# A change to a kernel

A Trainium2 kernel in raw Bass. Each change is traced through the code before it is run; then its result is given, and at the end why.

## The inputs

From the reference program:

~~~python
kernel_name = 'mk_xattn_ffn_d4_seqx_r8_94c0ba'
~~~

The reference program's inputs, by name, type and shape:

~~~text
x: float32 [32, 64, 128]
ctx_1024: float32 [32, 64, 128]
L0_xattn_ln1_g: float32 [128]
L0_xattn_ln1_b: float32 [128]
L0_xattn_ln2_g: float32 [128]
L0_xattn_ln2_b: float32 [128]
L0_xattn_Wq: float32 [128, 1024]
L0_xattn_Wkv: float32 [128, 2048]
L0_xattn_Wo: float32 [1024, 128]
L0_ffn_ln_gamma: float32 [128]
L0_ffn_ln_beta: float32 [128]
L0_ffn_fc1_q: int32 [128, 512]
L0_ffn_fc1_scales: float32 [1, 512]
L0_ffn_fc1_bias: float32 [512]
L0_ffn_fc2_q: int32 [512, 128]
L0_ffn_fc2_scales: float32 [4, 128]
L0_ffn_fc2_bias: float32 [128]
L1_xattn_Wq: float32 [128, 128]
L1_xattn_bq: float32 [128]
L1_xattn_Wk: float32 [128, 128]
L1_xattn_bk: float32 [128]
L1_xattn_Wv: float32 [128, 128]
L1_xattn_bv: float32 [128]
L1_xattn_Wo: float32 [128, 128]
L1_xattn_bo: float32 [128]
L1_ffn_w_r1: float32 [128, 32]
L1_ffn_b_r1: float32 [32]
L1_ffn_w_r2: float32 [32, 8]
L1_ffn_b_r2: float32 [8]
L1_ffn_w_h1: float32 [128, 32]
L1_ffn_b_h1: float32 [32]
L1_ffn_w_h2: float32 [32, 1]
L1_ffn_b_h2: float32 [1]
L1_ffn_expert_w1: float32 [8, 256, 64]
L1_ffn_expert_b1: float32 [8, 64]
L1_ffn_expert_w2: float32 [8, 64, 384]
L1_ffn_expert_b2: float32 [8, 384]
L1_ffn_w_s1: float32 [256, 64]
L1_ffn_b_s1: float32 [64]
L1_ffn_w_s2: float32 [64, 384]
L1_ffn_b_s2: float32 [384]
L1_ffn_shared_weight: float32 []
L1_ffn_w_f1: float32 [128, 256]
L1_ffn_b_f1: float32 [256]
L1_ffn_w_f2: float32 [256, 128]
L1_ffn_b_f2: float32 [128]
L1_ffn_integration_weight: float32 [128]
L1_ffn_mu: float32 [128]
L2_xattn_Wq: float32 [128, 128]
L2_xattn_bq: float32 [128]
L2_xattn_Wk: float32 [128, 128]
L2_xattn_bk: float32 [128]
L2_xattn_Wv: float32 [128, 128]
L2_xattn_bv: float32 [128]
L2_xattn_Wo: float32 [128, 128]
L2_xattn_bo: float32 [128]
L2_ffn_W_in: float32 [128, 512]
L2_ffn_b_in: float32 [512]
L2_ffn_W_out: float32 [512, 128]
L2_ffn_b_out: float32 [128]
L3_xattn_Wq: float32 [128, 128]
L3_xattn_bq: float32 [128]
L3_xattn_Wk: float32 [128, 128]
L3_xattn_bk: float32 [128]
L3_xattn_Wv: float32 [128, 128]
L3_xattn_bv: float32 [128]
L3_xattn_Wo: float32 [128, 128]
L3_xattn_bo: float32 [128]
L3_ffn_gate_w: float32 [8, 128]
L3_ffn_weight: float32 [8, 128, 128]
~~~

## The kernel

This version passes the check below. Parts that the changes do not touch are left out, as marked.

~~~python
from contextlib import ExitStack
import numpy as np
import concourse.bass as bass
from concourse import mybir
F32 = mybir.dt.float32
BF16 = mybir.dt.bfloat16
I32 = mybir.dt.int32
U32 = mybir.dt.uint32
ALU = mybir.AluOpType
ACT = mybir.ActivationFunctionType
AX = mybir.AxisListType
B, S, D = 32, 64, 128
P = 128
TILES = B * S // P
BANKS = 8
# ... lines 16 to 51 left out
        for fills, job, n, k in jobs:
# ... lines 53 to 57 left out
        self.at, self.banks, self.per_pair = {}, banks or {}, None
    def bank(self, job, t):
        b = self.banks[job]
        return b[t.n] if isinstance(b, dict) else b[t.n % 2]
    def before(self, job, t, more=0):
# ... lines 63 to 68 left out
    at, n = {}, 0
    for name, width in parts:
        at[name] = (n, width)
# ... lines 72 to 94 left out
def build(nc, A, out, stop=99):
    banks = Banks()
    ctx = ExitStack()
    with ctx:
        def sb(name, shape, dt=F32):
            return ctx.enter_context(nc.sbuf_tensor(name, shape, dt))
# ... lines 101 to 120 left out
        def col(table, at, name, i=0, n=1):
# ... lines 122 to 136 left out
        twiceb = sb("twiceb", [P, P], BF16)
        m1b = sb("m1b", [P, P], BF16)
        m23b = sb("m23b", [P, 2, 512], BF16)
# ... lines 140 to 175 left out
        psum = ctx.enter_context(nc.psum_tensor("psum", [P, BANKS, 512], F32))
        def ps(k, n=512, m=0):
            return psum[:, k, m:m + n]
        full = [sem(f"bank_full{k}") for k in range(BANKS)]
        free = [sem(f"bank_free{k}") for k in range(BANKS)]
        def fill(pe, plan, job, t):
            pe.wait_ge(free[plan.bank(job, t)], plan.before(job, t, 1))
# ... lines 183 to 207 left out
        def sp_load_be2(sp):
# ... lines 209 to 212 left out
            sel = A["const"][0:E, slice(CONST["sel"][0], CONST["sel"][0] + EC * P)].rearrange("e (c h k) -> e c h k", c=EC, h=2)
# ... lines 214 to 221 left out
        def sp_load_w1f(sp):
            def put(name, src, rows=slice(0, P), a=0, width=None):
# ... lines 224 to 235 left out
            low, high = slice(0, HE), slice(HE, P)
# ... lines 237 to 309 left out
        def dve_setup(dve):
            have(dve, "const")
            nc.vector.tensor_copy(identb[:, :], ident)
            for r in (slice(0, S), slice(S, P)):
                nc.vector.tensor_copy(twiceb[r, :].rearrange("p (b k) -> p b k", b=2), ident[r, r].unsqueeze(1).to_broadcast((S, 2, S)))
            nc.vector.tensor_copy(m1b[:, :], mat(const, CONST, "m1"))
            for n in range(2):
                m = nc.vector.tensor_copy(m23b[:, n, :].rearrange("p (h k) -> p h k", k=S),
# ... lines 318 to 505 left out
        FRONT_DVE = [("add2", 10), ("max0", 4), ("silu", 8), ("max1", 4), ("as", 9), ("own", 0), ("ctx", 1), ("add1", 8), ("again", 6), ("inv0", 4),
                     ("p", 9), ("add0", 5), ("inv1", 4), ("queries", 3), ("apply", 0), ("apply2", 10), ("turn0", 4), ("apply1", 8), ("ctx apply", 1),
                     ("att", 9), ("apply0", 5), ("again apply", 6), ("turn1", 4), ("q3", 3)]
        FRONT_POOL = [("root2", 10), ("own", 0), ("ctx", 1), ("root1", 8), ("again", 6), ("probs0", 4), ("root0", 5), ("probs1", 4), ("bias0", 6),
# ... lines 510 to 814 left out
        def largest(dve, t, b):
            filled(dve, a0, f"s{b}a", t)
            filled(dve, a0, f"s{b}b", t)
            nc.vector.tensor_reduce(negmax0[:, b, :], psum[:, 2 * b:2 * b + 2, :].rearrange("p a (g k) -> p (a g) k", g=4),
# ... lines 819 to 824 left out
        def front_dve(dve, kind, n_tile):
# ... lines 826 to 843 left out
            if kind == "own":
# ... lines 845 to 899 left out
        def probs(pool, t, b):
            pool.wait_ge(a0_rsum, t.times(2, b + 1))
            for half in range(2):
                g = slice(4 * half, 4 * half + 4)
                pool.tensor_tensor(p0[:, b, g, :], e0[:, b, g, :], rsum0[:, b, g].unsqueeze(2).to_broadcast((P, 4, P)),
                                   ALU.mult).then_inc(a0_probs, 1)
        def front_pool(pool, kind, n_tile):
# ... lines 907 to 909 left out
            if kind == "own":
# ... lines 911 to 960 left out
        def front_dve_run(dve):
            for step in range(FULL_STEPS):
# ... lines 963 to 965 left out
                if step == FIRST_SCORES:
                    first = ("own", "ctx", "max0", "max1", "inv0", "queries")
# ... lines 968 to 983 left out
        SIDE = {"A": slice(0, HE), "B": slice(HE, P)}
# ... lines 985 to 1060 left out
        DVE_END = [of_last("err"), ("own", 0), ("own", 1), ("apply", 0), ("apply", 1), ("own", 2), ("own", 3), of_last("clamp"), ("apply", 2),
                   ("apply", 3), ("own", 4), of_last("S"), ("apply", 4), of_last("U"), of_last("E"), of_last("P"), ("max", 0), ("s", 0), of_prev("G"),
                   ("max", 1), ("s", 1), ("own", 5), of_prev("Z"), of_last("G"), ("apply", 5), of_last("Z")]
        POOL_END = [("root", 0), ("root", 1), ("own", 0), ("own", 1), ("root", 2), ("root", 3), ("own", 2), ("own", 3), ("root", 4), ("own", 4), ("km", 0), ("km", 1),
                    ("km", 2), ("root", 5), ("own", 5), ("km", 3)]
# ... lines 1066 to 1070 left out
        ATT_DVE = [("own", 0), ("max", 4), ("tail", 8), ("add", 7), ("s", 4), ("rsum", 6), ("stats", 7), ("av", 6), ("apply", 0)]
        ATT_POOL = [("root", 0), ("km", 2), ("tail", 7), ("bias", 8), ("own", 1)]
# ... lines 1073 to 1089 left out
        def att_plain(order):
            return att_steps([(kind, lag) for kind, lag in order if kind not in ("lnt0", "own", "apply", "root")])
# ... lines 1092 to 1220 left out
        def w1(name, a=0, b=None, rows_=slice(0, P)):
# ... lines 1222 to 1234 left out
        def f1_pe(pe, x):
# ... lines 1236 to 1247 left out
            if kind == "L":
                k = start("lg")
                stored(pe, f1, "rh", t)
                for i in range(TC):
                    m = nc.tensor.matmul(ps(k, E, E * i), f1_rb[:, n, i * P:(i + 1) * P], w1("r2", rows_=slice(0, 32)), start=True, stop=True)
                m.then_inc(full[k], 1)
            if kind == "O":
                k = start("oh")
                pe.wait_ge(f1_onehot[n], nth(c, 1, 1))
                bank = psum[0:96, k, :].bitcast(BF16)
# ... lines 1258 to 1322 left out
        def f1_act(act, x):
# ... lines 1324 to 1328 left out
            if kind == "R":
                k = take("rh")
                nc.scalar.activation(f1_rb[:, n, :], psum[0:32, k, :], ACT.Gelu, bias=vec("b_r1")[0:32, :]).then_inc(free[k], 1)
# ... lines 1332 to 1334 left out
            if kind == "O":
                k = take("oh")
                nc.scalar.activation(f1_ohT[:, n, :], psum[0:96, k, :].bitcast(BF16)[:, 0:C1], ACT.Copy).then_inc(free[k], 1)
# ... lines 1338 to 1373 left out
            if kind == "F":
                k, r = take(f"hh{it}"), SIDE["B"]
                nc.scalar.activation(f1_bb[r, n, 0, :], psum[r, k, :], ACT.Gelu, bias=col(v1f, VECS, "b_h1")[r, :]).then_inc(free[k], 1)
# ... lines 1377 to 1387 left out
        def f1_dve(dve, x, chain):
# ... lines 1389 to 1478 left out
            if kind == "P":
                for i, parts in ((slice(0, 1), "s"), (slice(1, 3), "AB")):
# ... lines 1481 to 1551 left out
        pool_parts.append(f1_pool_run)
        pe_parts.append(f1_pe_run)
        act_parts.append(f1_act_run)
        dve_parts.append(f1_dve_run)
        def f1_over(eng):
            for c in range(N1 - 2, N1):
                stored(eng, f1, "xo", At(c))
        def sp_load_later(sp):
            f1_over(sp)
            for name, dst, src in LATER:
                sp.dma_start(dst, src).then_inc(loaded[name], 16)
        sp_parts.append(sp_load_later)
        HALF = H2 // 2
        QUAD = H2 // 4
        used["n"] = ARENA - (2 * 2 * HALF * 18 + HALF + QUAD)
        Vx = carve(2 * 2 * HALF * 18).rearrange("p (u g c) -> p u g c", u=2, c=18)
        head8 = carve(HALF)
        head4 = carve(QUAD)
        a_cleared, a_half, a_built = sem("a_cleared"), sem("a_half"), sem("a_built")
        v3 = w0[:, NW3F + 8:NW3F + 8 + B * S]
        km3 = [x.rearrange("p (i b h k) -> p i b h k", i=TC, b=2, h=QUAD) for x in (
            sclA[:, :, :].rearrange("p h d -> p (h d)"), prjB[:, :, :].rearrange("p h d -> p (h d)"), ctx_tok[:, :], w1f[:, 0:B * S])]
        bk3 = sb("bk3", [P, QUAD])
        v3_built = sem("v3_built")
        ahead = {}
        last_tiles = {}
        def form_keys(pe, plan, job, at, c):
            k = plan.bank(job, at)
            fill(pe, plan, job, at)
            nc.tensor.matmul(ps(k), wgt(3, "k"), cT[:, c * C1:(c + 1) * C1], start=True, stop=True).then_inc(full[k], 1)
        def form_values(pe, plan, job, at, c):
            k = plan.bank(job, at)
            fill(pe, plan, job, at)
            for i in range(TC):
                for b in range(2):
                    for r in range(2):
                        w = wgt(3, "v").rearrange("p (g q c) -> p g q c", q=2, c=DH2)[:, :, r, :]
                        x = cT[:, c * C1 + i * P + b * S:c * C1 + i * P + (b + 1) * S]
                        m = nc.tensor.matmul(psum[r * S:(r + 1) * S, k, i * P + b * S:i * P + (b + 1) * S], x, w, start=True, stop=True)
            m.then_inc(full[k], 1)
        def keep_keys(act, c, pieces=range(4)):
            plan, job, at = ahead["K", c]
            k = plan.bank(job, at)
            filled(act, plan, job, at)
            if c == 0:
                act.wait_ge(a_half, 3)
            for h in pieces:
                m = nc.scalar.activation(km3[c][:, :, :, h, :], ps(k).rearrange("p (i b k) -> p i b k", i=TC, b=2), ACT.Identity,
                                         bias=bk3[:, h:h + 1], scale=head4[:, h:h + 1])
                if h == QUAD - 1:
                    m.then_inc(free[k], 1)
        def keep_values(act, c):
            plan, job, at = ahead["V", c]
            k = plan.bank(job, at)
            filled(act, plan, job, at)
            nc.scalar.activation(v3[:, c * C1:(c + 1) * C1], ps(k), ACT.Copy).then_inc(free[k], 1)
        def kept(eng, what, t):
            stored(eng, *ahead[what, t.n // TC])
        def attention(n, before, bias, own=None):
            late = own is not None
            a = f1 if late else a3
            if late:
                before = Tail(a, own, job="lnt0", norm=normF)
            tail = Tail(a, bias, norm=normA if late else normE)
            used["n"] = 10 * C1 if late else 21 * C1
            km = carve(2 * 2 * QUAD * S).rearrange("p (u b h k) -> p u b h k", u=2, b=2, h=QUAD)
            qT2 = carve(2 * P).rearrange("p (u q) -> p u q", u=2)
            e2 = carve(2 * H2 * S).rearrange("p (u h k) -> p u h k", u=2, h=H2)
            pT2 = carve(2 * HALF * P).rearrange("p (u g q) -> p u g q", u=2, g=HALF)
            o2 = carve(2 * D).rearrange("p (u d) -> p u d", u=2)
            oT2 = carve(P)
            rs2 = carve(2 * H2).rearrange("p (u h) -> p u h", u=2)
            max2 = carve(2 * H2).rearrange("p (u h) -> p u h", u=2)
            kT2 = carve(2 * P).rearrange("p (u k) -> p u k", u=2) if late else None
            assert used["n"] <= (24 * C1 if late else ARENA - (2 * 2 * HALF * 18 + HALF + QUAD)), used
            spread, maxed, exped, inverted = (sem(f"a{n}_{x}") for x in ("spread", "max", "exp", "rsum"))
            def on_pe(pe, kind, n_tile):
                t = At(n_tile)
                if (kind, n, n_tile) in ATT_CLOCK:
                    fill(pe, a, kind, t)
                    keep_clock(pe, a.bank(kind, t), ATT_CLOCK[kind, n, n_tile])
                if kind == "s":
                    u = t.n % 2
                    for i in (0, 2, 1, 3):
                        r = slice(i // 2 * S, (i // 2 + 1) * S)
                        fill(pe, a, f"s{i}", t)
                        nc.tensor.matmul(ps(a.bank(f"s{i}", t), QUAD * S), twiceb[r, :], m23b[r, n - 2, 0:QUAD * S], start=True, stop=False)
                    stored(pe, a, "qk", t)
                    if n == 3:
                        kept(pe, "K", t)
                    else:
                        pe.wait_ge(spread, t.times(1, 1))
                    keys = km3[t.n // TC][:, t.n % TC, :, :, :] if n == 3 else km[:, u, :, :, :]
                    for i in range(4):
                        r, k = slice(i * 32, (i + 1) * 32), a.bank(f"s{i}", t)
                        for b in range(2):
                            m = nc.tensor.matmul(psum[b * S:(b + 1) * S, k, 0:QUAD * S], qT2[r, u, b * S:(b + 1) * S],
                                                 keys[r, b, :, :].rearrange("p h k -> p (h k)"), start=False, stop=True)
                        m.then_inc(full[k], 1)
                if kind == "K":
                    form_keys(pe, a, "K", t, t.n)
                if kind == "V":
                    form_values(pe, a, "V", t, t.n)
                if kind == "lnt":
                    tail.turn(pe, t)
                if kind == "v":
                    k = a.bank("v", t)
                    fill(pe, a, "v", t)
                    for b in range(2):
                        for r in range(2):
                            w = wgt(n, "v").rearrange("p (g q c) -> p g q c", q=2, c=DH2)[:, :, r, :]
                            m = nc.tensor.matmul(psum[r * S:(r + 1) * S, k, b * S:(b + 1) * S], cT[:, t.n * P + b * S:t.n * P + (b + 1) * S],
                                                 w, start=True, stop=True)
                    m.then_inc(full[k], 1)
                if kind == "ot":
                    k = a.bank("ot", t)
                    fill(pe, a, "ot", t)
                    stored(pe, a, "av", t)
                    nc.tensor.transpose(ps(k, P), o2[:, t.n % 2, :], ident).then_inc(full[k], 1)
                if kind == "t":
                    pe.wait_ge(exped, t.times(1, 1))
                    for i in (1, 0):
                        k = a.bank(f"t{i}", t)
                        fill(pe, a, f"t{i}", t)
                        for j in range(4):
                            h = i * HALF + 2 * j
                            m = nc.tensor.transpose(ps(k, P, j * P), e2[:, t.n % 2, h:h + 2, :].rearrange("p h k -> p (h k)"), ident)
                        m.then_inc(full[k], 1)
                if kind == "out":
                    k = a.bank("out", t)
                    fill(pe, a, "out", t)
                    stored(pe, a, "ot", t)
                    nc.tensor.matmul(ps(k, D), oT2, wgt(n, "o"), start=True, stop=True).then_inc(full[k], 1)
                if kind == "av":
                    u, k = t.n % 2, a.bank("av", t)
                    fill(pe, a, "av", t)
                    if n == 3:
                        pe.wait_ge(v3_built, t.n + 1)
                    else:
                        stored(pe, a, "v", t)
                    for i in range(2):
                        stored(pe, a, f"t{i}", t)
                    for g in range(HALF):
                        for b in range(2):
                            m = nc.tensor.matmul(psum[b * S:(b + 1) * S, k, g * 18:(g + 1) * 18], pT2[:, u, g, b * S:(b + 1) * S],
                                                 Vx[:, u, b * HALF + g, :], start=True, stop=True)
                    m.then_inc(full[k], 1)
                if kind == "qk":
                    k = a.bank("qk", t)
                    if t.n == 0:
                        have(pe, "cT")
                    fill(pe, a, "qk", t)
                    if n == 2:
                        nc.tensor.matmul(ps(k, P, P), wgt(n, "k"), cols(cT, t), start=True, stop=True)
                    lnT_of(pe, before, t)
                    nc.tensor.matmul(ps(k, P), wgt(n, "q"), cols(lnT, t), start=True, stop=True).then_inc(full[k], 1)
                if kind == "lnt0":
                    before.turn(pe, t)
            def on_act(act, kind, n_tile):
                t = At(n_tile)
                if kind == "exp table":
                    act.preload_act_table(ACT.Exp)
                if kind == "lnt":
                    tail.store(act, t)
                if kind == "Kh":
                    keep_keys(act, t.n // QUAD, [t.n % QUAD])
                if kind == "v":
                    u = t.n % 2
                    if n == 3:
                        kept(act, "V", t)
                        x, done = cols(v3, t), v3_built
                    else:
                        filled(act, a, "v", t)
                        x, done = ps(a.bank("v", t), D), free[a.bank("v", t)]
                    if t.n == 0 and n == 2:
                        act.wait_ge(a_built, 2)
                    if t.n >= 2:
                        filled(act, a, "av", t - 2)
                    for r in range(2):
                        rows_ = slice(r * S, (r + 1) * S)
                        m = nc.scalar.activation(Vx[rows_, u, :, r * 9:r * 9 + DH2], x[rows_, :].rearrange("p (g c) -> p g c", c=DH2), ACT.Copy)
                    m.then_inc(done, 1)
                if kind == "ot":
                    k = a.bank("ot", t)
                    filled(act, a, "ot", t)
                    nc.scalar.activation(oT2, ps(k, P), ACT.Copy).then_inc(free[k], 1)
                if kind == "t":
                    u = t.n % 2
                    for i in (1, 0):
                        k = a.bank(f"t{i}", t)
                        filled(act, a, f"t{i}", t)
                        nc.scalar.activation(pT2[:, u, 4 * i:4 * i + 4, :], ps(k), ACT.Copy).then_inc(free[k], 1)
                if kind == "qk":
                    u, k = t.n % 2, a.bank("qk", t)
                    filled(act, a, "qk", t)
                    if t.n >= 2:
                        filled(act, a, "s3", t - 2)
                    if n == 2:
                        nc.scalar.activation(kT2[:, u, :], ps(k, P, P), ACT.Identity, bias=vec("a2_bk"))
                    nc.scalar.activation(qT2[:, u, :], ps(k, P), ACT.Identity, bias=bqs[:, n - 1:n], scale=DH2 ** -0.5).then_inc(free[k], 1)
                if kind == "lnt0":
                    before.store(act, t)
                if kind == "s":
                    for i in range(4):
                        stored(act, a, f"s{i}", t)
                    nc.scalar.activation(e2[:, t.n % 2, :, :], e2[:, t.n % 2, :, :], ACT.Exp).then_inc(exped, 1)
            def on_dve(dve, kind, n_tile):
                t = At(n_tile)
                if kind == "own":
                    if t.n % TC == 0:
                        stored(dve, f1, "xo", At(t.n // TC))
                    before.norm.stats(dve, xt(t), t, before.base)
                if kind == "max":
                    u = t.n % 2
                    for i in range(4):
                        filled(dve, a, f"s{i}", t)
                    s = psum[:, 0:4, 0:QUAD * S].rearrange("p a (h k) -> p a h k", k=S)
                    nc.vector.tensor_reduce(max2[:, u, :], s, AX.X, ALU.max).then_inc(maxed, 1)
                if kind == "tail":
                    tail.apply(dve, t)
                if kind == "add":
                    tail.add(dve, t, stats=False)
                if kind == "s":
                    u = t.n % 2
                    if t.n >= 2:
                        filled(dve, a, "t0", t - 2)
                    dve.wait_ge(maxed, t.times(1, 1))
                    nc.vector.tensor_tensor(e2[:, u, :, :].rearrange("p (a h) k -> p a h k", h=QUAD), psum[:, 0:4, 0:QUAD * S].rearrange("p a (h k) -> p a h k", k=S),
                                            max2[:, u, :].rearrange("p (a h) -> p a h", h=QUAD).unsqueeze(3).to_broadcast((P, 4, QUAD, S)), ALU.subtract) \
# ... lines 1781 to 1804 left out
            def on_pool(pool, kind, n_tile):
# ... lines 1806 to 1808 left out
                if kind == "km":
# ... lines 1810 to 1815 left out
                    pool.tensor_tensor(km[:, u, :, :, :], kT2[:, u, :].rearrange("p (b k) -> p b k", b=2).unsqueeze(2).to_broadcast((P, 2, QUAD, S)),
                                       head4.unsqueeze(1).unsqueeze(3).to_broadcast((P, 2, QUAD, S)), ALU.mult).then_inc(spread, 1)
# ... lines 1818 to 1821 left out
                if kind == "own":
                    before.add_bias(pool, t)
            def pool_clear(pool):
                pool.wait_ge(f1_derived_ready, 2)
                pool.wait_ge(crow_ready, 2)
                pool.memset(Vx.rearrange("p u g c -> p (u g c)"), 0.0).then_inc(a_cleared, 1)
            def dve_build(dve):
                dve.wait_ge(a_cleared, 1)
                head = mat(const, CONST, "head")
                nc.vector.tensor_tensor(head8, head[:, 0:HALF], head[:, HALF:H2], ALU.add).then_inc(a_half, 1)
                dve.wait_ge(a_half, 1)
                nc.vector.tensor_tensor(head4, head8[:, 0:QUAD], head8[:, QUAD:HALF], ALU.add).then_inc(a_half, 1)
                dve.wait_ge(a_half, 2)
                nc.vector.tensor_scalar(bk3[:, :], head4, vec("a3_bk"), None, ALU.mult).then_inc(a_half, 1)
                nc.vector.tensor_copy(Vx.rearrange("p u g (r c) -> p (u g) r c", c=9)[:, :, :, DH2],
                                      mat(const, CONST, "half").unsqueeze(1).to_broadcast((P, 4 * HALF, 2))).then_inc(a_built, 2)
# ... lines 1838 to 1854 left out
        tail_a2 = attention(2, None, [mat(rows, ROWS, "f2_bo")], own=[crow[:, 0, :]])
# ... lines 1856 to 1948 left out
        def f2_dve_first(dve):
            def link(m):
                f2_link(dve, m)
            def top(name, plan, job, done):
                k = plan.bank(job, T0)
                filled(dve, plan, job, T0)
                nc.vector.tensor_reduce(sm(name)[0:1, :], psum[0:1, k, 0:P], AX.X, ALU.max).then_inc(done, 1)
# ... lines 1956 to 1993 left out
        def largest_row(pe, name, plan, job, own):
            k = plan.bank(job, T0)
            fill(pe, plan, job, T0)
            pe.wait_ge(own, 1)
            nc.tensor.transpose(psum[0:1, k, 0:P], sm(name), ident).then_inc(full[k], 1)
# ... lines 1999 to 2134 left out
        def f3_act(act, kind, n):
            if kind == "f3 tanh":
                act.wait_ge(f3_gap, n + 1)
                nc.scalar.activation(tanh3[:, slice(*G3[n])], gap3[:, slice(*G3[n])], ACT.Tanh, scale=0.5).then_inc(f3_tanh, 1)
# ... lines 2139 to 2155 left out
        def f3_dve(dve, kind, n, count):
# ... lines 2157 to 2160 left out
            if kind == "f3 top":
                a, b = G3[n]
                r, n_ = slice(a, b), b - a
# ... lines 2164 to 2181 left out
            if kind == "f3 weights":
                r, n_ = slice(*G3[n]), G3[n][1] - G3[n][0]
# ... lines 2184 to 2381 left out
~~~

## The check

Each version is built for the chip and then run in the instruction-level simulator with its race detector on. The run must end, and the outputs must be finite and agree with the reference within bounds. A version can fail by a data race, a semaphore race, a deadlock, NaN or inf, wrong values, a read of memory that it has not written, or a refusal by the build. The simulator fills memory that was never written with NaN and refuses most reads of bytes that still belong to an earlier tile.

## Change 1, to the kernel above

~~~diff
--- before.py
+++ after.py
@@ -1632,10 +1632,14 @@
                     keep_clock(pe, a.bank(kind, t), ATT_CLOCK[kind, n, n_tile])
                 if kind == "s":
                     u = t.n % 2
-                    for i in (0, 2, 1, 3):
-                        r = slice(i // 2 * S, (i // 2 + 1) * S)
-                        fill(pe, a, f"s{i}", t)
-                        nc.tensor.matmul(ps(a.bank(f"s{i}", t), QUAD * S), twiceb[r, :], m23b[r, n - 2, 0:QUAD * S], start=True, stop=False)
+                    for own in range(2):
+                        for i in ((1, 0, 3, 2) if own else range(4)):
+                            r, job = slice(i * 32, (i + 1) * 32), f"s{i ^ own}"
+                            if not own:
+                                fill(pe, a, job, t)
+                            for b in range(2):
+                                nc.tensor.matmul(psum[b * S:(b + 1) * S, a.bank(job, t), 0:QUAD * S], twiceb[r, b * S:(b + 1) * S],
+                                                 m23b[r, n - 2, 0:QUAD * S], start=not own, stop=False)
                     stored(pe, a, "qk", t)
                     if n == 3:
                         kept(pe, "K", t)
~~~

### Trace

1. The diff has one hunk, in `on_pe`, kind `"s"`. Four mask matmuls with K=64, M=128, N=256 become sixteen with K=32, M=64, N=256. They touch banks `s0` to `s3`, `twiceb`, `m23b`, and the `free` waits inside `fill`. The score matmuls, `full` increments and later waits stay as they were.

2. Are the values the same? `twiceb[r, :]` holds an identity twice, side by side, in each half of 64 rows. The old `s0` received `m23b` rows 0-63 in both halves of the output. Now `own=0, i=0` gives `s0` rows 0-31 with zeros in the other 32 outputs, and `own=1, i=1` adds rows 32-63. For `s1`, `i=1` then `i=0` give the same union. `s2` takes rows 64-95 then 96-127, and `s3` takes 96-127 then 64-95. Each bank ends with the half that the old code put there.

3. Are the jobs right? With `own=1` the order (1, 0, 3, 2) XOR 1 names `s0, s1, s2, s3`. With `own=0` the order is also `s0` to `s3`. Each bank gets two contributions per `b`, so no bank is missed or counted twice.

4. Could `start` erase something? For `b=0` the first matmul clears quadrants 0 and 1 of the bank, and for `b=1` it clears quadrants 2 and 3. The Trainium skill's PSUM page limits the clear to one bank and the quadrants written. The second pass has `start=False` and adds, as do the scores with `start=False, stop=True`. All 256 columns of all four quadrants have been started by then.

5. Is a wait lost? `fill(pe, a, job, t)` runs under `if not own` for all four jobs, before the first write to each bank. The second pass reuses banks already taken, and no increment of `full` or `free` was added. Semaphore counts are unchanged at t=0, a middle tile and the last.

6. Are the operands legal? A 32-row stationary slice at 0, 32, 64 or 96, with 64 output partitions at 0 or 64, is the form of the existing `qT2[r, u, b * S:(b + 1) * S]` score matmul. Both new inputs are BF16 SBUF slices within their tensors: `twiceb` columns 0-127 and `m23b` columns 0-255. Their writers stand in `dve_setup` and cover all the rows used in the old code, so no new bytes are read.

7. Do two row tiles now share a bank? Old `s0` was written from rows 0-63, then by scores from rows 0-31, which lie inside that range. In the same way `s1` used rows 0-63 then 32-63, and `s2` and `s3` stayed inside rows 64-127. Every later writer of a bank shared row groups with the earlier one.

8. Now bank `s0` is written by row tile 0 (matmuls 1 and 2), by row tile 32 (matmuls 9 and 10), then by row tile 0 for the scores. `s1` alternates 32, 0, 32; `s2` alternates 64, 96, 64; `s3` alternates 96, 64, 96. No semaphore wait lies between the two mask passes. The last four banks' waits come only with `stored(pe, a, "qk", t)`, which says nothing about mask matmuls.

9. Does queue order close this? The TensorE page measures matmuls starting and ending in program order. Matmul 9 needs row tile 32, held by matmul 3, which started after matmul 1; with equal N, matmul 1 should have ended. So an actual overlap in time looks unlikely. Yet the PSUM page states that different row tiles cannot access one bank at the same time, that the ISA does not restrict it, and that software must synchronise them. It also records a collision for two row tiles of one tiling mode in one bank and quadrant. Here that pair is separated by timing alone.

10. The remaining neighbours close: `m.then_inc(full[k], 1)` still follows the last score matmul of each bank, so readers see finished sums. How strictly the race detector treats row tiles cannot be read from the lines.

11. Arithmetic, flags, waits and shapes hold. The one exposed place is the pair of row tiles writing each score bank, new in this version and without a wait between. If rejected, it will be as a PSUM bank conflict at the first `"s"` step; the forecast leans that way, with real doubt because issue order separates the pair in time.

Verdict before the run: it fails with a data race (chance of passing: 44 in 100).

### Result

The version failed with a data race.

~~~text
PsumBankConflict: PSUM bank conflict (core 0): PE WRITE(psum) and the earlier PE WRITE(psum) both use PSUM bank 0, partitions 0-31, and nothing orders them: the earlier instruction is PE instruction #1951 and engine PE is only synchronized with PE instructions through #1948. PSUM collision: two Tensor Engine matmuls from different row tiles (stationary operands at SBUF partitions 0 and 32, tiling mode 32x64) write the same PSUM bank quadrant (partitions 0-63 and 0-63) without ordering. The PE array runs different row tiles of one tiling mode concurrently; on trn2 this is NRT error 1004 (PSUM_COLLISION) at 4 or more fp32 columns per matmul and silently wrong sums at 1-2 columns.
Prior Instruction I-3448 :  PE Matmult wait:S[bank_free0]>=80 out=[dt.float32@psum_set:[[4096, 64], [1, 256]]] in=[dt.bfloat16@m23b_set:[[1024, 32], [1, 256]], dt.bfloat16@twiceb_set:[[128, 32], [1, 64]]] start_tensor_calc=True stop_tensor_calc=False tile_size=(32, 64) tile_position=(0, 0) 
Current Instruction I-3459 :  PE Matmult out=[dt.float32@psum_set:[[4096, 64], [1, 256]]] in=[dt.bfloat16@m23b_set+32768:[[1024, 32], [1, 256]], dt.bfloat16@twiceb_set+4096:[[128, 32], [1, 64]]] start_tensor_calc=False stop_tensor_calc=False tile_size=(32, 64) tile_position=(32, 0) 
~~~

## Trying a fix

Step 8 found it: I-3448, PE #1951, is matmul 1 at row tile 0, and I-3459 is matmul 9 at row tile 32, both in bank 0; PE is synchronized only through #1948. Writing the foreign half first leaves one crossing per bank for a completion wait.

~~~diff
--- before.py
+++ after.py
@@ -1608,4 +1608,5 @@
         def kept(eng, what, t):
             stored(eng, *ahead[what, t.n // TC])
+        crossed = sem("a_crossed")
         def attention(n, before, bias, own=None):
             late = own is not None
@@ -1625,5 +1626,6 @@
             kT2 = carve(2 * P).rearrange("p (u k) -> p u k", u=2) if late else None
             assert used["n"] <= (24 * C1 if late else ARENA - (2 * 2 * HALF * 18 + HALF + QUAD)), used
-            spread, maxed, exped, inverted = (sem(f"a{n}_{x}") for x in ("spread", "max", "exp", "rsum"))
+            spread = sem(f"a{n}_spread") if n == 2 else None
+            maxed, exped, inverted = (sem(f"a{n}_{x}") for x in ("max", "exp", "rsum"))
             def on_pe(pe, kind, n_tile):
                 t = At(n_tile)
@@ -1634,11 +1636,14 @@
                     u = t.n % 2
                     for own in range(2):
-                        for i in ((1, 0, 3, 2) if own else range(4)):
-                            r, job = slice(i * 32, (i + 1) * 32), f"s{i ^ own}"
+                        for i in (range(4) if own else (1, 0, 3, 2)):
+                            r, job = slice(i * 32, (i + 1) * 32), f"s{i ^ 1 ^ own}"
                             if not own:
                                 fill(pe, a, job, t)
                             for b in range(2):
-                                nc.tensor.matmul(psum[b * S:(b + 1) * S, a.bank(job, t), 0:QUAD * S], twiceb[r, b * S:(b + 1) * S],
-                                                 m23b[r, n - 2, 0:QUAD * S], start=not own, stop=False)
+                                m = nc.tensor.matmul(psum[b * S:(b + 1) * S, a.bank(job, t), 0:QUAD * S], twiceb[r, b * S:(b + 1) * S],
+                                                     m23b[r, n - 2, 0:QUAD * S], start=not own, stop=False)
+                        if not own:
+                            m.then_inc(crossed, 1)
+                            pe.wait_ge(crossed, (n - 2) * TILES + t.n + 1)
                     stored(pe, a, "qk", t)
                     if n == 3:
~~~

The last matmul of the first pass signals its completion, so all eight end before the second pass; that pass and the scores then share one row tile per bank, where queue order suffices. One semaphore serves both attentions and takes the place of the third attention's `spread`, which nothing printed uses, so the total stays level. The count assumes that attention 2 finishes its sixteen score steps before attention 3 starts. A left-out use of that `spread` would break the build. Chance of passing: 83 in 100.

The patched version passed the check.

The pass confirms the cure: one completion wait per tile on `crossed` orders the two mask passes, and the scores then stay in the second pass's row tile. All sixteen small matmuls remain. The single wait spans all four banks, so the second pass starts only after the whole first pass has ended. That the semaphore total stays level, and that attention 2 goes first, rested on left-out lines. The patched version was not run on a chip.

## Why change 1 failed

The deciding rule is in the message and on the PSUM page of the Trainium skill: row tiles of one tiling mode must not write one bank quadrant without ordering.

Before the change, one K=64 mask matmul per bank carried both 32-row halves, and its rows contained those of the scores that followed. No second mask matmul from another row tile existed. Whether this pair overlaps in time on a chip was not run.

The trace in hindsight. The forecast was right. Steps 8 and 9 decided it: row tiles alternate within a bank, and software must order them. Step 8 is false in "The last four banks' waits come only with `stored(pe, a, "qk", t)`": the bank waits are the four `fill(pe, a, job, t)` calls of the first pass. Step 9's "an actual overlap in time looks unlikely" is a guess from issue timing, and neither run tests it. The doubt of step 10 about the detector is settled: it tracks row tiles and did not accept issue order between two different ones, while the patched version, with a completion wait between them, passed. Step 11's "at the first `"s"` step" is not confirmed by the message.

To carry over. When a matmul into a shared PSUM bank is split along K, list the stationary start partition of each write; two different row tiles of one tiling mode in one bank quadrant need real ordering, such as a wait on the earlier matmul's completion, and TensorE issue order does not count. Put the writes of one row tile next to each other, so that fewer crossings need a wait.
